# Final layer norm spread over the last expert's output, with token halves through the first output matrix

A Trainium2 kernel in raw Bass, reviewed for correctness before it was run.

## The reference

~~~python
import numpy as np
import jax
import jax.numpy as jnp
def _softmax(x, axis=-1):
    return jax.nn.softmax(x, axis=axis)
def _gelu(x):
    return jax.nn.gelu(x, approximate=True)
def _silu(x):
    return jax.nn.silu(x)
def _sigmoid(x):
    return jax.nn.sigmoid(x)
def _layernorm(x, axis=-1, eps=1e-05):
    m = jnp.mean(x, axis=axis, keepdims=True)
    v = jnp.var(x, axis=axis, keepdims=True)
    return (x - m) / jnp.sqrt(v + eps)
def _scatter_add(tgt, idx, src, axis=0):
    return tgt.at[idx].add(src)
def _segment_sum(src, seg, n):
    return jax.ops.segment_sum(src, seg, n)
kernel_name = 'mk_gnn_ffn_d1_gnn_r16_8578fa'
def setup_inputs(seed: int=0):
    np.random.seed(seed)
    _w = jnp.asarray
    def _rec_inputs():
        import jax
        import jax.numpy as jnp
        _gk = jax.random.key(seed)
        x = -0.000364 + 1 * jax.random.normal(jax.random.fold_in(_gk, 1), (625, 768), jnp.float32)
        src = jax.random.randint(jax.random.fold_in(_gk, 2), (10000,), 0, 625, jnp.int32)
        dst = jax.random.randint(jax.random.fold_in(_gk, 3), (10000,), 0, 625, jnp.int32)
        _o = jnp.argsort(dst, stable=True)
        src = src[_o]
        dst = dst[_o]
        edge_type_8 = jax.random.randint(jax.random.fold_in(_gk, 12), (10000,), 0, 8, jnp.int32)
        return (x, src, dst, edge_type_8)
    x, src, dst, edge_type_8 = _rec_inputs()
    def _L0_gnn_setup():
        import jax, jax.numpy as jnp
        import numpy as np
        N, IN, OUT, R, E = (1250, 768, 768, 8, 20000)
        def _rgcn_conv(x, src, dst, etype, W, root, b):
            num_nodes = x.shape[0]
            num_rel = W.shape[0]
            x_src = x[src]
            seg = dst * num_rel + etype
            sums = jax.ops.segment_sum(x_src, seg, num_segments=num_nodes * num_rel)
            cnt = jax.ops.segment_sum(jnp.ones((src.shape[0],), dtype=x.dtype), seg, num_segments=num_nodes * num_rel)
            mean = sums / jnp.maximum(cnt, 1.0)[:, None]
            mean = mean.reshape(num_nodes, num_rel, -1)
            out = jnp.einsum('nri,rio->no', mean, W)
            return out + x @ root + b
        key = jax.random.key(seed)
        ks = jax.random.split(key, 9)
        x = jax.random.normal(ks[0], (N, IN), dtype=jnp.float32)
        edge_index = jax.random.randint(ks[1], (2, E), 0, N, dtype=jnp.int64)
        edge_type = jax.random.randint(ks[2], (E,), 0, R, dtype=jnp.int64)
        s1 = 1.0 / np.sqrt(IN)
        s2 = 1.0 / np.sqrt(OUT)
        W1 = jax.random.normal(ks[3], (R, IN, OUT), dtype=jnp.float32) * s1
        root1 = jax.random.normal(ks[4], (IN, OUT), dtype=jnp.float32) * s1
        b1 = jnp.zeros((OUT,), dtype=jnp.float32)
        W2 = jax.random.normal(ks[5], (R, OUT, OUT), dtype=jnp.float32) * s2
        root2 = jax.random.normal(ks[6], (OUT, OUT), dtype=jnp.float32) * s2
        b2 = jnp.zeros((OUT,), dtype=jnp.float32)
        return {'x': x, 'edge_index': edge_index, 'edge_type': edge_type, 'W1': W1, 'root1': root1, 'b1': b1, 'W2': W2, 'root2': root2, 'b2': b2}
    _L0_gnn_all = _L0_gnn_setup()
    _L0_gnn_in = {k: v for k, v in _L0_gnn_all.items() if k in ('W1', 'root1', 'b1', 'W2', 'root2', 'b2')}
    del _L0_gnn_all
    def _L0_ffn_setup():
        import jax, jax.numpy as jnp
        import numpy as np
        E = 16
        D = 768
        K = D // 2
        SI = 2 * D
        B, N = (8, 256)
        def _moe_mlp(x, gw, uw, dw):
            return jax.nn.silu(x @ gw) * (x @ uw) @ dw
        key = jax.random.key(seed)
        ks = jax.random.split(key, 20)
        s = lambda fan_in: 1.0 / np.sqrt(fan_in)
        inp = {}
        inp['hidden_states'] = jax.random.normal(ks[0], (B, N, D), jnp.float32)
        inp['posembed'] = jax.random.normal(ks[1], (E, D), jnp.float32)
        inp['pos_w'] = jax.random.uniform(ks[2], (D, D), jnp.float32, -s(D), s(D))
        inp['pos_b'] = jax.random.uniform(ks[3], (D,), jnp.float32, -s(D), s(D))
        inp['gate_w'] = jax.random.uniform(ks[4], (D, D), jnp.float32, -s(D), s(D))
        inp['gate_b'] = jax.random.uniform(ks[5], (D,), jnp.float32, -s(D), s(D))
        inp['eg_w'] = jax.random.uniform(ks[6], (E, K, D), jnp.float32, -s(K), s(K))
        inp['eu_w'] = jax.random.uniform(ks[7], (E, K, D), jnp.float32, -s(K), s(K))
        inp['ed_w'] = jax.random.uniform(ks[8], (E, D, D), jnp.float32, -s(D), s(D))
        inp['sg_w'] = jax.random.uniform(ks[9], (D, SI), jnp.float32, -s(D), s(D))
        inp['su_w'] = jax.random.uniform(ks[10], (D, SI), jnp.float32, -s(D), s(D))
        inp['sd_w'] = jax.random.uniform(ks[11], (SI, D), jnp.float32, -s(SI), s(SI))
        inp['ln_g'] = jnp.ones((D,), jnp.float32)
        inp['ln_b'] = jnp.zeros((D,), jnp.float32)
        inp['m1_w'] = jax.random.uniform(ks[12], (D, D), jnp.float32, -s(D), s(D))
        inp['m1_b'] = jax.random.uniform(ks[13], (D,), jnp.float32, -s(D), s(D))
        inp['m2_w'] = jax.random.uniform(ks[14], (D, D), jnp.float32, -s(D), s(D))
        inp['m2_b'] = jax.random.uniform(ks[15], (D,), jnp.float32, -s(D), s(D))
        return inp
    _L0_ffn_all = _L0_ffn_setup()
    _L0_ffn_in = {k: v for k, v in _L0_ffn_all.items() if k in ('posembed', 'pos_w', 'pos_b', 'gate_w', 'gate_b', 'eg_w', 'eu_w', 'ed_w', 'sg_w', 'su_w', 'sd_w', 'ln_g', 'ln_b', 'm1_w', 'm1_b', 'm2_w', 'm2_b')}
    del _L0_ffn_all
    return {'x': x, 'src': src, 'dst': dst, 'edge_type_8': edge_type_8, 'L0_gnn_W1': _L0_gnn_in['W1'], 'L0_gnn_root1': _L0_gnn_in['root1'], 'L0_gnn_b1': _L0_gnn_in['b1'], 'L0_gnn_W2': _L0_gnn_in['W2'], 'L0_gnn_root2': _L0_gnn_in['root2'], 'L0_gnn_b2': _L0_gnn_in['b2'], 'L0_ffn_posembed': _L0_ffn_in['posembed'], 'L0_ffn_pos_w': _L0_ffn_in['pos_w'], 'L0_ffn_pos_b': _L0_ffn_in['pos_b'], 'L0_ffn_gate_w': _L0_ffn_in['gate_w'], 'L0_ffn_gate_b': _L0_ffn_in['gate_b'], 'L0_ffn_eg_w': _L0_ffn_in['eg_w'], 'L0_ffn_eu_w': _L0_ffn_in['eu_w'], 'L0_ffn_ed_w': _L0_ffn_in['ed_w'], 'L0_ffn_sg_w': _L0_ffn_in['sg_w'], 'L0_ffn_su_w': _L0_ffn_in['su_w'], 'L0_ffn_sd_w': _L0_ffn_in['sd_w'], 'L0_ffn_ln_g': _L0_ffn_in['ln_g'], 'L0_ffn_ln_b': _L0_ffn_in['ln_b'], 'L0_ffn_m1_w': _L0_ffn_in['m1_w'], 'L0_ffn_m1_b': _L0_ffn_in['m1_b'], 'L0_ffn_m2_w': _L0_ffn_in['m2_w'], 'L0_ffn_m2_b': _L0_ffn_in['m2_b']}
def reference(x, src, dst, edge_type_8, L0_gnn_W1, L0_gnn_root1, L0_gnn_b1, L0_gnn_W2, L0_gnn_root2, L0_gnn_b2, L0_ffn_posembed, L0_ffn_pos_w, L0_ffn_pos_b, L0_ffn_gate_w, L0_ffn_gate_b, L0_ffn_eg_w, L0_ffn_eu_w, L0_ffn_ed_w, L0_ffn_sg_w, L0_ffn_su_w, L0_ffn_sd_w, L0_ffn_ln_g, L0_ffn_ln_b, L0_ffn_m1_w, L0_ffn_m1_b, L0_ffn_m2_w, L0_ffn_m2_b):
    import jax
    import jax.numpy as jnp
    def _L0_gnn_ref(x, edge_index, edge_type, W1, root1, b1, W2, root2, b2):
        import jax, jax.numpy as jnp
        import numpy as np
        N, IN, OUT, R, E = (1250, 768, 768, 8, 20000)
        def _rgcn_conv(x, src, dst, etype, W, root, b):
            num_nodes = x.shape[0]
            num_rel = W.shape[0]
            x_src = x[src]
            seg = dst * num_rel + etype
            sums = jax.ops.segment_sum(x_src, seg, num_segments=num_nodes * num_rel)
            cnt = jax.ops.segment_sum(jnp.ones((src.shape[0],), dtype=x.dtype), seg, num_segments=num_nodes * num_rel)
            mean = sums / jnp.maximum(cnt, 1.0)[:, None]
            mean = mean.reshape(num_nodes, num_rel, -1)
            out = jnp.einsum('nri,rio->no', mean, W)
            return out + x @ root + b
        src, dst = (edge_index[0], edge_index[1])
        h = _rgcn_conv(x, src, dst, edge_type, W1, root1, b1)
        h = jax.nn.relu(h)
        out = _rgcn_conv(h, src, dst, edge_type, W2, root2, b2)
        return out
    def _L0_ffn_ref(hidden_states, posembed, pos_w, pos_b, gate_w, gate_b, eg_w, eu_w, ed_w, sg_w, su_w, sd_w, ln_g, ln_b, m1_w, m1_b, m2_w, m2_b):
        import jax, jax.numpy as jnp
        import numpy as np
        E = 16
        D = 768
        K = D // 2
        SI = 2 * D
        B, N = (8, 256)
        def _moe_mlp(x, gw, uw, dw):
            return jax.nn.silu(x @ gw) * (x @ uw) @ dw
        pe = jax.nn.softmax(posembed @ pos_w + pos_b, axis=-1)
        y = _moe_mlp(hidden_states, sg_w, su_w, sd_w)
        for i in range(E):
            gate_feature = hidden_states * pe[i] @ gate_w + gate_b
            gate_weight, gate_idx = jax.lax.top_k(gate_feature, K)
            gate_weight = jax.nn.softmax(gate_weight, axis=-1)
            gathered = jnp.take_along_axis(hidden_states, gate_idx, axis=-1)
            y = y + _moe_mlp(gathered * gate_weight, eg_w[i], eu_w[i], ed_w[i])
        mu = jnp.mean(y, axis=-1, keepdims=True)
        var = jnp.mean(jnp.square(y - mu), axis=-1, keepdims=True)
        yn = (y - mu) * jax.lax.rsqrt(var + 1e-06) * ln_g + ln_b
        return jax.nn.silu(yn @ m1_w + m1_b) @ m2_w + m2_b
    edge_index = jnp.stack([src, dst])
    x = x + _L0_gnn_ref(_layernorm(x, axis=-1), edge_index, edge_type_8, L0_gnn_W1, L0_gnn_root1, L0_gnn_b1, L0_gnn_W2, L0_gnn_root2, L0_gnn_b2)
    x = x + _L0_ffn_ref(_layernorm(x, axis=-1)[None], L0_ffn_posembed, L0_ffn_pos_w, L0_ffn_pos_b, L0_ffn_gate_w, L0_ffn_gate_b, L0_ffn_eg_w, L0_ffn_eu_w, L0_ffn_ed_w, L0_ffn_sg_w, L0_ffn_su_w, L0_ffn_sd_w, L0_ffn_ln_g, L0_ffn_ln_b, L0_ffn_m1_w, L0_ffn_m1_b, L0_ffn_m2_w, L0_ffn_m2_b)[0]
    return x
_drawn_inputs = setup_inputs
def setup_inputs(seed=0):
    import zlib
    import numpy as np
    out = dict(_drawn_inputs(seed))
    spreads = {'L0_gnn_b1': (0.0, 0.1),
     'L0_gnn_b2': (0.0, 0.311),
     'L0_ffn_ln_g': (1.0, 0.6),
     'L0_ffn_ln_b': (0.0, 0.8)}
    factors = {'L0_ffn_posembed': 64.0,
     'L0_ffn_pos_w': 64.0,
     'L0_ffn_pos_b': 64.0,
     'L0_ffn_gate_w': 64.0,
     'L0_ffn_gate_b': 64.0,
     'L0_ffn_eg_w': 64.0,
     'L0_ffn_eu_w': 64.0,
     'L0_ffn_ed_w': 64.0,
     'L0_ffn_m1_b': 29.274,
     'L0_ffn_m2_b': 8.0}
    for name, (base, spread) in spreads.items():
        noise = np.random.default_rng([zlib.crc32(name.encode()), seed]).standard_normal(out[name].shape)
        drawn = base * np.exp(spread * noise) if base else spread * noise
        out[name] = jnp.asarray(drawn.astype(out[name].dtype))
    for name, factor in factors.items():
        out[name] = (out[name] * factor).astype(out[name].dtype)
    return out
~~~

## The kernel before

This version passed the check below.

Parts that the change does not touch are left out, as marked.

~~~python
import math
from contextlib import ExitStack
import concourse.bass as bass
import concourse.mybir as mybir
F32 = mybir.dt.float32
BF16 = mybir.dt.bfloat16
I32 = mybir.dt.int32
U32 = mybir.dt.uint32
ALU = mybir.AluOpType
ACT = mybir.ActivationFunctionType
AX_X = mybir.AxisListType.X
TOK, D = 625, 768
NREL, NEDGE = 8, 10000
NEXP, KTOP = 16, 384
SI = 2 * D
TP = 125
NT = TOK // TP
P = 128
KD = D // P
KK = KTOP // P
KS = SI // P
EC = 125
NC = NEDGE // EC
NB = 9
NCP = -(-NC // NB) * NB
CU = 5
HALF = D // 2
BLK, RUN = 3, 256
GRP = BLK * NT
JOINED = 448
BANK = 512
TOK_HALVES = [(0, 313), (313, 312)]
LN_EPS1, LN_EPS2 = 1e-5, 1e-6
WHOLE = 2.0 ** 23
# ... lines 35 to 55 left out
STAGES = sort_stages()
NS = len(STAGES)
FLIP = [s[0] for s in STAGES].index("flip")
JOIN = [s[0] for s in STAGES].index("join")
MASK = 2 * BANK
NMASK = 3
# ... lines 62 to 70 left out
APART = [s[:2] for s in STAGES].index(("sort", RUN // 2))
UNITS = [(s, part, parts) for s, stage in enumerate(STAGES)
         for parts in [1 if s > JOIN and comparisons(stage) <= MASK else 2] for part in range(parts)]
JOINT = [APART, STAGES.index(("sort", RUN // 2, RUN // 16))]
HALVES = [unit for unit in UNITS if unit[0] < APART]
WHOLES = [unit for unit in UNITS if APART <= unit[0] <= JOIN]
TOPS = [unit for unit in UNITS if unit[0] > JOIN]
# ... lines 78 to 85 left out
BETWEEN = merged()
WOVEN = [unit for two in zip(BETWEEN, TOPS) for unit in two] + BETWEEN[len(TOPS):]
SORTED = 2 * len(TOPS) - 1
# ... lines 89 to 107 left out
LARGE = [unit for unit in WHOLES if unit[0] < JOIN]
OPENING = Turn(HALVES + WHOLES, len(HALVES + LARGE), 0)
REGULAR = Turn(WOVEN + WHOLES, len(WOVEN + LARGE), 1, OPENING)
CLOSING = Turn(TOPS, 0, NEXP, REGULAR, NEXP - 1)
# ... lines 112 to 183 left out
def build(nc, x, src, dst, etype, gnn, ffn, out):
    y_dram = nc.dram_tensor("messages_dram", (TOK * NREL, D), F32, kind="Internal").ap()
    cinv_dram = nc.dram_tensor("inverse_count_dram", (TOK * NREL, 1), F32, kind="Internal").ap()
    x1_dram = nc.dram_tensor("residual_dram", (TOK, D), F32, kind="Internal").ap()
    def tiles(dram):
        return dram.rearrange("(t p) d -> p t d", p=TP)
    def chunks(dram):
        return dram.rearrange("(k p) n -> p k n", p=P)
    with ExitStack() as whole:
        def keep(name, shape, dt=F32):
            return whole.enter_context(nc.sbuf_tensor(name, shape, dt))
        ident = keep("ident", [P, P])
        neg_ident = keep("neg_ident", [P, P])
        ones = keep("ones", [1, P])
        zeros = keep("zeros", [1, BANK], BF16)
        pe_t = keep("pe_t", [P, KD, NEXP])
        pe_now = keep("pe_now", [P, KD])
        h_tok = keep("h_tok", [TP, NT, D])
        h_feat = keep("h_feat", [P, KD, TOK])
        xs = keep("xs", [P, 2, KD, TP])
        feat = keep("feat", [TP, NT * D])
        gate_w = keep("gate_w", [P, KD, D])
        gate_b = keep("gate_b", [1, D])
        gate_loaded = whole.enter_context(nc.semaphore("gate_loaded"))
        m1_loaded = whole.enter_context(nc.semaphore("m1_loaded"))
        graph(nc, x, src, dst, etype, gnn, ffn, tiles, chunks, y_dram, cinv_dram, x1_dram, ident, neg_ident, ones, zeros,
              pe_t, pe_now, h_tok, h_feat, xs, feat, gate_w, gate_b, gate_loaded)
        y_tok = keep("y_tok", [TP, NT, D])
        experts(nc, ffn, chunks, ident, neg_ident, ones, zeros, pe_t, pe_now, h_tok, h_feat, xs, feat, y_tok, gate_w,
                gate_b, m1_loaded)
        output(nc, ffn, tiles, chunks, ident, ones, x1_dram, y_tok, gate_w, m1_loaded, out)
def by_tile(rows):
    return [rows[:, t, :] for t in range(NT)]
def mixed_tiles(flat):
    mixed = flat.rearrange("p (i b t) -> p t b i", b=BLK, t=NT)
    return [mixed[:, t, :, :] for t in range(NT)]
def normalise(dve, link, rows, result, stats, mean_var, rstd, eps, std_asked, std_ready):
    for t in range(NT):
        for half in range(2):
            dve.bn_stats(stats[:, t, half, :], rows[:, t, half * HALF:(half + 1) * HALF])
    link(dve.engine_nop())
    for t in range(NT):
        last = dve.bn_aggr(mean_var[:, t, :], stats[:, t, :, :])
    link(last)
    dve.tensor_scalar(rstd[:, :], mean_var[:, :, 1], eps, None, ALU.add).then_inc(std_asked, 1)
    dve.wait_ge(std_ready, 1)
    link(dve.reciprocal(rstd[:, :], rstd[:, :]))
    for t in range(NT):
# ... lines 232 to 235 left out
    return last
def chain(engine, sem):
    count = [0]
    def link(instruction):
# ... lines 240 to 243 left out
def settle(engine, waits_over):
    engine.sem_inc(waits_over, 1)
def turn_tile(pe, slot, row_chunk, ident):
    for k in range(KD):
        last = pe.transpose(slot[:, k // 3, (k % 3) * TP:(k % 3 + 1) * TP], row_chunk(k), ident[0:TP, 0:TP])
    return last
def take_tile(act, h_feat, slot, t):
    return act.copy(h_feat[:, :, t * TP:(t + 1) * TP].rearrange("p (a b) c -> p a b c", a=2),
                    slot[:, :, 0:3 * TP].rearrange("p a (b c) -> p a b c", c=TP))
def normalise_tile(dve, link, row, result, stats, mean_var, rstd, eps, asked, answered):
    for half in range(2):
        last = dve.bn_stats(stats[:, half, :], row[:, half * HALF:(half + 1) * HALF])
    link(last)
    link(dve.bn_aggr(mean_var, stats))
    dve.tensor_scalar(rstd, mean_var[:, 1:2], eps, None, ALU.add).then_inc(asked, 1)
    answered()
    link(dve.reciprocal(rstd, rstd))
# ... lines 261 to 265 left out
def graph(nc, x, src, dst, etype, gnn, ffn, tiles, chunks, y_dram, cinv_dram, x1_dram, ident, neg_ident, ones, zeros, pe_t,
          pe_now, h_tok, h_feat, xs, feat, gate_w, gate_b, gate_loaded):
    with ExitStack() as ctx:
        def sb(name, shape, dt=F32):
            return ctx.enter_context(nc.sbuf_tensor(f"{name}_g", shape, dt))
        def sem(name):
            return ctx.enter_context(nc.semaphore(f"{name}_g"))
        def of_layers(name):
            return [sem(f"{name}_{layer}") for layer in range(len(gnn))]
        GU = 8
        LAST = NREL // 2 - 1
        COUNTING = NC // (2 * CU)
# ... lines 278 to 317 left out
        slots = [ctx.enter_context(nc.psum_tensor(f"ps_graph_{j}", [P, 2, BANK], F32)) for j in range(4)]
# ... lines 319 to 365 left out
        def _(sync):
            def load_relation(layer, j):
                sync.dma_start(w_rel[j][:, :, :], chunks(gnn[layer][0][j])).then_inc(w_loaded[layer][j], 16)
            def load_root(layer):
                _, root, b = gnn[layer]
                sync.dma_start(root_b[:, :], b.rearrange("(a n) -> a n", a=1)).then_inc(root_loaded[layer], 16)
                sync.dma_start(root_w[:, :, :], chunks(root)).then_inc(root_loaded[layer], 16)
            def load_gate():
                columns_of = chunks(ffn["gate_w"]).rearrange("p k (b h x) -> p k h b x", b=BLK, h=2)
# ... lines 375 to 395 left out
            for t in range(NT):
                sync.dma_start(x_tok[:, t, :], tiles(x)[:, t, :]).then_inc(x_loaded[t], 16)
            for j in range(2):
                load_relation(0, j)
            sync.dma_start(pos_e[:, :], ffn["posembed"]).then_inc(pos_loaded, 16)
            sync.dma_start(pos_b[:, :], ffn["pos_b"].rearrange("(a n) -> a n", a=1)).then_inc(pos_loaded, 16)
            sync.dma_start(pos_w[:, :, :], chunks(ffn["pos_w"])).then_inc(pos_loaded, 16)
            load_root(0)
            for layer in range(len(gnn)):
# ... lines 405 to 426 left out
            for t in range(NT):
                sync.wait_ge(x1_ready, t + 1)
                sync.dma_start(tiles(x1_dram)[:, t, :], x_tok[:, t, :]).then_inc(x1_stored, 16)
            sync.wait_ge(x1_stored, 16 * NT)
            sync.wait_ge(cinv_stored, 16)
# ... lines 432 to 497 left out
        def _(pe):
# ... lines 499 to 581 left out
            for layer in range(len(gnn)):
# ... lines 583 to 608 left out
                for t, _, count, before in spans_of(pe):
                    slot = slots[t % 4]
                    with pe.Fori(0, count) as turn:
                        for j in range(NB):
                            pe.wait_ge(row_got[layer][j], (before + turn) * 16 + 16)
                            pe.wait_ge(hot_ready[layer], (before + turn) * NB + (j + 1))
                            for half in range(2):
                                last = pe.matmul(slot[0:TP, half, 0:HALF], hot[:, j, :],
# ... lines 617 to 622 left out
                    if t >= 1:
                        pe.wait_ge(taken if layer == 0 else normed[1], t)
                        if layer == 0 and t == 1:
                            turn_pos()
# ... lines 627 to 638 left out
                    if layer == 1 and t == 4:
                        gate(2, slots[2])
                pe.wait_ge(taken if layer == 0 else normed[1], NT)
                turn_features(layer + 1, NT - 1)
                if layer == 0:
# ... lines 644 to 655 left out
        def _(act):
            def take_features(n, t):
                act.wait_ge(turned[n], t + 1)
                take_tile(act, h_feat, slots[t % 4], t).then_inc(feat_taken[n], 1)
            def std(layer, t):
                act.wait_ge(std_asked, layer * NT + t + 1)
                act.activation(rstd[:, t:t + 1], rstd[:, t:t + 1], ACT.Sqrt).then_inc(std_ready, 1)
            def take_gate(t, slot):
                for half in range(2):
# ... lines 665 to 672 left out
            for layer in range(len(gnn)):
# ... lines 674 to 677 left out
                if layer == 0:
                    for t in range(NT):
# ... lines 680 to 684 left out
                        act.activation(h_tok[:, t, :].rearrange("p (a b) -> p a b", a=2), slots[t % 4][0:TP, :, 0:HALF],
                                       ACT.Relu).then_inc(taken, 1)
                        if t >= 1:
                            take_features(1, t - 1)
# ... lines 689 to 702 left out
        def _(dve):
            link = chain(dve, dve_link)
            def edges():
# ... lines 706 to 709 left out
                dve.scalar_tensor_tensor(made[:, 1, :], edges_f[:, 2, :], float(NREL), edges_f[:, 1, :],
                                         ALU.mult, ALU.add).then_inc(edges_made, 1)
                dve.tensor_reduce(ends[:, 0:1], edges_f[:, 2, :], AX_X, ALU.min)
                link(dve.tensor_reduce(ends[:, 1:2], edges_f[:, 2, :], AX_X, ALU.max))
# ... lines 714 to 748 left out
            def invert_counts():
# ... lines 750 to 753 left out
                link(last)
                dve.reciprocal(counts[:, :], counts[:, :]).then_inc(cinv_made, 1)
            def residual(t):
                dve.wait_ge(summed[1], t + 1)
# ... lines 758 to 760 left out
                normalise_tile(dve, link, x_tok[:, t, :], mixed[t], stats[:, t, :, :], mean_var[:, t, :],
                               rstd[:, t:t + 1], LN_EPS1, std_asked, lambda: dve.wait_ge(std_ready, NT + t + 1)
                               ).then_inc(normed[1], 1)
            edges()
            make_spans()
            for t in range(NT):
                dve.wait_ge(x_loaded[t], 16)
                normalise_tile(dve, link, x_tok[:, t, :], h_tok[:, t, :], stats[:, t, :, :], mean_var[:, t, :],
                               rstd[:, t:t + 1], LN_EPS1, std_asked, lambda: dve.wait_ge(std_ready, t + 1)
                               ).then_inc(normed[0], 1)
            for layer in range(len(gnn)):
                dve.sem_inc(dve_took[layer], 1)
# ... lines 773 to 789 left out
                for t, first, count, before in spans_of(dve):
                    with dve.Fori(0, count) as turn:
                        for j in range(NB):
                            dve.wait_ge(chunk_done[layer], (before + turn) * NB + (j + 1))
                            dve.tensor_copy(idx_now[:, j:j + 1], msg_idx[:, bass.ds(chunk(first, turn, j), 1)]
                                            ).then_inc(idx_copied[layer], 1)
# ... lines 796 to 801 left out
                        dve.wait_ge(feat_taken[1], 1)
                        dve.tensor_copy(pos_t[:, :, :], ps_pos).then_inc(pos_copied, 1)
                    if layer == 1 and t >= 1:
                        residual(t - 1)
                if layer == 0:
                    dve.wait_ge(logits, 1)
                    link(dve.tensor_reduce(pe_max[:, :], ps_logit, mybir.AxisListType.XY, ALU.max))
                    dve.tensor_scalar(pe_max[:, :], pe_max[:, :], -1.0, None, ALU.mult).then_inc(pe_maxed, 1)
                    dve.wait_ge(pe_exped, 1)
                    link(dve.reciprocal(pe_sum[:, :], pe_sum[:, :]))
                    dve.tensor_scalar(pe_rows[:, :, :], pe_rows[:, :, :], pe_sum[:, :], None, ALU.mult
                                      ).then_inc(pe_scaled, 1)
                    dve.wait_ge(pe_turned, 1)
                    dve.tensor_copy(pe_t[:, :, :], ps_pe).then_inc(pe_made, 1)
            residual(NT - 1)
def experts(nc, ffn, chunks, ident, neg_ident, ones, zeros, pe_t, pe_now, h_tok, h_feat, xs, feat, y_tok, gate_w, gate_b,
            m1_loaded):
    with ExitStack() as ctx:
        def sb(name, shape, dt=F32):
            return ctx.enter_context(nc.sbuf_tensor(name, shape, dt))
        def sem(name):
            return ctx.enter_context(nc.semaphore(name))
        TURNS = [(t, 0, KK) for t in range(NT - 1)] + [(NT - 1, 0, KK - 1), (NT - 1, KK - 1, KK)]
        NTURN, NGU, NHALF = len(TURNS), KD * len(TOK_HALVES), 2 * NT
        SP = SI // KTOP
        SPF = SP // 2
        SGU = KK * len(TOK_HALVES)
        PIECE = 2 * SGU + NHALF
        PIECES = 2 * NHALF
        NSET, NKEPT = 3, 2
        AHEAD = NT - 1
        NIN, NEARLY, NLATE = NTURN + 2 * NGU, 2 * AHEAD, NHALF - 2 * AHEAD
        PER_TURN = NIN + 2 * NHALF
        OPEN_BASE = PIECES + NHALF
        SECOND_BASE = OPEN_BASE + PIECE
        SECOND_IN = SECOND_BASE + NEARLY + PIECE
        LOOP_BASE = SECOND_IN + NIN + NLATE
        LAST_BASE = LOOP_BASE + (NEXP - 3) * PER_TURN
        LAST_IN = LAST_BASE + NHALF + PIECE
        CLOSE_BASE = LAST_IN + NIN + NHALF
        END_BASE = CLOSE_BASE + PIECE
        assert PER_TURN % 2 == SECOND_BASE % 2 == SECOND_IN % 2 == LOOP_BASE % 2 == LAST_IN % 2 == END_BASE % 2 == 0
        assert (SPF, SP) == (2, 4)
        PAUSED = 3 * KK * HALF
        EXPS = SORTED + 2
        INVERT = EXPS + NT + 3
        SCALE = INVERT + 1
        BEGIN = SCALE + NT - 1
        def is_set(e, t):
            return t < AHEAD and not (isinstance(e, int) and e == 0)
        def before(e, of_expert, of_piece):
            done = SPF if not isinstance(e, int) or e < NEXP - 2 else SPF + 1 if e == NEXP - 2 else SP
            return e * of_expert + done * of_piece
# ... lines 855 to 879 left out
        mask_ps = ctx.enter_context(nc.psum_tensor("mask_ps", [P, NMASK * MASK], F32))
        slot_ps = ctx.enter_context(nc.psum_tensor("slot_ps", [P, 2 * BANK], F32))
        slots = [slot_ps[:, j * BANK:(j + 1) * BANK] for j in range(2)]
        last_keys = key_top[:, :].rearrange("p (j t) -> p j t", t=NT)
        last_pays = pay_top[:, :].rearrange("p (j t) -> p j t", t=NT)
        gu_loaded, down_loaded, loads_sent = sem("gu_loaded"), sem("down_loaded"), sem("loads_sent")
        filled, emptied = sem("filled"), sem("emptied")
        xs_ready, pe_now_ready, feat_ready = sem("xs_ready"), sem("pe_now_ready"), sem("feat_ready")
        hid_ready, y_added = sem("hid_ready"), sem("y_added")
        primed, seeded, maxed, minned, mask_made = (sem("primed"), sem("seeded"), sem("maxed"), sem("minned"),
                                                    sem("mask_made"))
        bias_set, bias_ready, slots_primed = sem("bias_set"), sem("bias_ready"), sem("slots_primed")
        kept_keys, kept_pays = sem("kept_keys"), sem("kept_pays")
        pay_copied, moved, pays_done, pay_set = sem("pay_copied"), sem("moved"), sem("pays_done"), sem("pay_set")
        pays_added, pays_taken = sem("pays_added"), sem("pays_taken")
        sort_waits, pool_waits = sem("sort_waits"), sem("pool_waits")
        max_ready, exp_ready, inv_ready = sem("max_ready"), sem("exp_ready"), sem("inv_ready")
        weighted, u_ready = sem("weighted"), sem("u_ready")
        block = ctx.enter_context(nc.Block())
        def in_banks(view):
            if len(view.shape) != 3 or view.shape[1] % 2 or columns(view) <= BANK:
                return view
            return view.rearrange("p (two r) x -> p two r x", two=2)
        def part_in_banks(view, turn, u):
            s, part, parts = turn.units[u]
            if s == APART:
                quarters = view.rearrange("p n (two x) -> p n two x", two=2)
                half = quarters.shape[3] // 2
                return quarters[:, :, :, part * half:part * half + half]
            view = part_of(view, part, parts)
            return view if s < JOIN else in_banks(view)
        def fewer(view, turn, u):
            part = turn.units[u][1]
            rows = view[:, part * 128:min(part * 128 + 128, JOINED - RUN), :]
# ... lines 914 to 993 left out
        PAUSE = (nothing, (), [PAUSED])
# ... lines 995 to 998 left out
        def down_parts(nf):
            return [[KK * HALF] * (nf // KK)] * NHALF
        def halves_of(parts, tiles=range(NT)):
            return [(t, half, parts[2 * t + half]) for t in tiles for half in range(2)]
        def asked(flag, parts):
# ... lines 1004 to 1017 left out
        def _(sync):
# ... lines 1019 to 1048 left out
            settle(sync, loads_sent)
            sync.dma_start(gate_w[:, :, :], chunks(ffn["m1_w"])).then_inc(m1_loaded, 16)
            load_piece(2, LAST_BASE + NHALF, LAST_BASE + NHALF)
            load_expert(NEXP - 2, LAST_BASE + NHALF + 2 * SGU, LAST_IN + NIN)
# ... lines 1053 to 1055 left out
        def _(pe):
            def room(n):
                pe.wait_ge(emptied, n - 1)
            def turn_tile(n, bank, e, t, first, last_k, part):
                pe.wait_ge(u_ready, e * NT + (t + 1))
                room(n)
# ... lines 1062 to 1092 left out
            def down(n, bank, t, half, nf, down_w, loads, hids, part):
                if part == 0:
                    if hids is not None:
                        pe.wait_ge(hid_ready, hids + 1)
                        pe.wait_ge(down_loaded, loads * 16)
                    room(n)
# ... lines 1099 to 1101 left out
                if part == nf // KK - 1:
                    last.then_inc(filled, 1)
            def gate_products(e, base, tiles=range(NT)):
                return [(gate, (base + n, n % 2, e, t, half), parts) for n, (t, half, parts) in
                        enumerate(halves_of(gate_parts, tiles))]
# ... lines 1107 to 1114 left out
            def expert_in(e, base):
                turns = [(turn_tile, (base + n, n % 2, e, *place), parts)
                         for n, (place, parts) in enumerate(zip(TURNS, turn_parts))]
                return turns + hiddens(base + NTURN, base + NTURN, u_feat, KK, KD,
                                       lambda f: lambda bank, k: w_exp[:, bank * KK + k, f * P:(f + 1) * P],
                                       before(e, 1, 1) + 1)
            def expert_out(e, base):
                return downs(base, KD, w_exp, before(e, 1, 1) + 1, before(e, NGU, SGU) + NGU)
            def piece_in(q, base):
# ... lines 1124 to 1172 left out
        def _(pool):
# ... lines 1174 to 1229 left out
            def weigh(e, t):
                pool.wait_ge(exp_ready, e * NT + (t + 1))
                pool.tensor_tensor(mlp_in[:, t, :], mlp_in[:, t, :], last_pays[:, 0:KTOP, t],
                                   ALU.mult).then_inc(weighted, 1)
            def features_sorted(turn, i, u):
                pool.wait_ge(pays_done, turn.done("units", i, u))
                pool.wait_ge(pays_taken, turn.done("sums", i, u))
            def sort(turn, i, todo):
                for u in range(turn.n):
# ... lines 1239 to 1256 left out
            def begin_gate(e):
                set_pe(e)
                for t in range(2):
                    scale(e, t)
            pool.memset(y_tok[:, :, :], 0.0).then_inc(y_added, 1)
            pool.wait_ge(y_added, 1)
            pool.sem_inc(hid_ready, 1)
            pool.sem_inc(pe_now_ready, 1)
# ... lines 1265 to 1286 left out
        def _(act):
            def turned(n, bank, ys, t, first, last):
                if t == 0:
                    act.wait_ge(y_added, ys + 1)
                act.wait_ge(filled, n + 1)
                act.copy(u_feat[:, first:last, t * TP:(t + 1) * TP],
                         slots[bank][:, 0:(last - first) * TP].rearrange("p (k c) -> p k c", c=TP)).then_inc(emptied, 1)
            def mixed(n, bank, pair_n, hids, f, first, count):
                act.wait_ge(filled, n + 1)
                if bank == 0:
                    act.wait_ge(hid_ready, hids + max(pair_n, 1))
                    act.activation(hid[:, f, first:first + count], slots[0][:, 0:count], ACT.Silu).then_inc(emptied, 1)
                else:
                    act.copy(up_act[:, pair_n % 2, 0:count], slots[1][:, 0:count]).then_inc(emptied, 1)
# ... lines 1301 to 1328 left out
            def summed(n, bank, ys, t, half):
                act.wait_ge(filled, n + 1)
                act.wait_ge(y_added, ys + max(2 * t + half, 1))
                act.copy(y_part[:, half, :], slots[bank][0:TP, 0:HALF]).then_inc(emptied, 1)
            def gate_products(e, base, tiles=range(NT)):
                return [(take_feat, (base + n, n % 2, e, t, half), parts) for n, (t, half, parts) in
                        enumerate(halves_of(gate_parts, tiles))]
# ... lines 1336 to 1342 left out
            def expert_in(e, base):
                turns = [(turned, (base + n, n % 2, before(e, NHALF, NHALF), *place), parts)
                         for n, (place, parts) in enumerate(zip(TURNS, turn_parts))]
                return turns + hiddens(base + NTURN, KK, KD, before(e, NGU, SGU))
            def expert_out(e, base):
                return downs(base, KD, before(e, NHALF, NHALF))
            def piece_in(q, base):
# ... lines 1350 to 1352 left out
            def piece(q, base):
                return piece_in(q, base) + [PAUSE] + piece_out(q, base)
            def now(products):
                for work, args, _ in products:
                    work(*args)
# ... lines 1358 to 1374 left out
            def copy_pays(turn, i, u):
# ... lines 1376 to 1378 left out
                act.wait_ge(pays_done, turn.done("units", i, turn.needs[u]))
                act.wait_ge(pays_taken, turn.done("sums", i, turn.needs[u]))
                first, second, larger, smaller = payloads(turn, u)
                if s == JOIN:
# ... lines 1383 to 1386 left out
            def exponentials(e, t):
                act.activation(mlp_in[:, t, :], last_keys[:, 0:KTOP, t], ACT.Exp,
                               bias=neg_max[:, t:t + 1], accum_out=exp_sum[:, t:t + 1]).then_inc(exp_ready, 1)
            def keys_sorted(turn, i, e, u):
                act.wait_ge(maxed, turn.done("units", i, u))
# ... lines 1392 to 1441 left out
                    REGULAR, with_biases(expert_out(i - 2, base) + gate_products(i + 1, base + NHALF, range(AHEAD))),
                    with_biases(expert_in(i - 1, base + (NHALF + NEARLY))
                                + gate_products(i + 1, base + (NHALF + NEARLY + NIN), range(AHEAD, NT))), 1), REGULAR)
            sort(REGULAR, NEXP - 1, beside_all(
                REGULAR, expert_out(NEXP - 3, LAST_BASE) + 2 * [PAUSE] + piece(2, LAST_BASE + NHALF),
                [PAUSE] + expert_in(NEXP - 2, LAST_IN) + [PAUSE] + expert_out(NEXP - 2, LAST_IN + NIN), 1), CLOSING)
            sort(CLOSING, NEXP, beside(CLOSING, piece_in(3, CLOSE_BASE), 1, 1, CLOSING.n - 3))
            keys_sorted(CLOSING, NEXP, NEXP - 1, CLOSING.n)
            for t in range(NT):
                exponentials(NEXP - 1, t)
            now(piece_out(3, CLOSE_BASE))
            act.wait_ge(inv_ready, NEXP)
            for t in range(NT):
                scale(NEXP - 1, t)
            now(expert_in(NEXP - 1, END_BASE))
            now(expert_out(NEXP - 1, END_BASE + NIN))
        @block.vector
        def _(dve):
            def larger_keys(turn, i, u):
                s, part, _ = turn.units[u]
                dve.wait_ge(seeded, turn.done("units", i, u + 1))
                if s == JOIN:
                    if turn is not OPENING:
                        dve.wait_ge(mask_made, turn.done("units", i, SORTED + 1))
                elif s > 0:
                    dve.wait_ge(mask_made, turn.done("units", i, turn.needs[u]))
                elif turn is not OPENING:
                    dve.wait_ge(maxed, turn.done("units", i, 0))
                    dve.wait_ge(minned, turn.done("minima", i, 0))
                if s == FLIP or (s == 0 and turn is not OPENING):
                    dve.wait_ge(kept_keys, i)
# ... lines 1473 to 1482 left out
            def first_pays(turn, i, u):
# ... lines 1484 to 1491 left out
                elif s == FLIP:
                    dve.wait_ge(pays_done, turn.done("units", i, turn.needs[u]))
                    dve.wait_ge(pays_taken, turn.done("sums", i, turn.needs[u]))
                    dve.wait_ge(kept_pays, i * NKEPT)
                    settle(dve, sort_waits)
                    dve.copy_predicated(larger, mask_of(turn, u), second).then_inc(pays_done, 1)
                else:
                    dve.wait_ge(pay_copied, turn.done("moves", i, u + 1))
                    if turn.shared[u]:
                        dve.wait_ge(pays_added, turn.done("sums", i, u + 1))
                    settle(dve, sort_waits)
                    dve.copy_predicated(larger, mask_of(turn, u), second).then_inc(moved, 1)
# ... lines 1504 to 1519 left out
            def top_key(turn, i, u):
                dve.wait_ge(maxed, turn.done("units", i, u))
                dve.tensor_scalar(neg_max[:, :], key_top[:, 0:NT], -1.0, None, ALU.mult).then_inc(max_ready, 1)
            def invert(e):
                dve.wait_ge(exp_ready, e * NT + NT)
                dve.reciprocal(exp_sum[:, :], exp_sum[:, :]).then_inc(inv_ready, 1)
            def sort(turn, i, following):
                for u in range(1, turn.streams):
# ... lines 1528 to 1554 left out
                    smaller_keys(turn, i, u)
                    first_pays(turn, i, u - 1)
                second_pays(turn, i, turn.n - 2)
                first_pays(turn, i, turn.n - 1)
                second_pays(turn, i, turn.n - 1)
            larger_keys(OPENING, 0, 0)
            smaller_keys(OPENING, 0, 0)
            sort(OPENING, 0, REGULAR)
            sort(REGULAR, 1, REGULAR)
            for i in range(2, NEXP - 1):
                sort(REGULAR, i, REGULAR)
            sort(REGULAR, NEXP - 1, CLOSING)
            close(CLOSING, NEXP)
            top_key(CLOSING, NEXP, CLOSING.n)
            invert(NEXP - 1)
def output(nc, ffn, tiles, chunks, ident, ones, x1_dram, y_tok, m1, m1_loaded, out):
    with ExitStack() as ctx:
        def sb(name, shape, dt=F32):
            return ctx.enter_context(nc.sbuf_tensor(f"{name}_o", shape, dt))
        def sem(name):
            return ctx.enter_context(nc.semaphore(f"{name}_o"))
        m2 = sb("m2", [P, KD, D])
        m1_b = sb("m1_b", [P, KD])
        ln_g = sb("ln_g", [P, KD])
        ln_b = sb("ln_b", [P, KD])
        m2_b = sb("m2_b", [1, D])
        x1 = sb("x1", [TP, NT, D])
        yn = sb("yn", [TP, NT, D])
        yn_feat = sb("yn_feat", [P, KD, TOK])
        hid = sb("hid", [P, KD, TOK])
        stats = sb("stats", [TP, NT, 2, 6])
        mean_var = sb("mean_var", [TP, NT, 2])
        rstd = sb("rstd", [TP, NT])
        slots = [ctx.enter_context(nc.psum_tensor(f"ps_out_{j}", [P, 2, BANK], F32)) for j in range(2)]
        vectors_loaded, rest_loaded = sem("vectors_loaded"), sem("rest_loaded")
        normed, turned, taken, scaled = sem("normed"), sem("turned"), sem("taken"), sem("scaled")
        first_done, hid_ready, second_done, added, stored = (sem("first_done"), sem("hid_ready"), sem("second_done"),
                                                             sem("added"), sem("stored"))
        std_asked, std_ready, dve_link = sem("std_asked"), sem("std_ready"), sem("dve_link")
        block = ctx.enter_context(nc.Block())
        @block.sync
        def _(sync):
            for tile, name in ((ln_g, "ln_g"), (ln_b, "ln_b"), (m1_b, "m1_b")):
                with nc.allow_non_contiguous_dma(reason="a few hundred values"):
                    sync.dma_start(tile[:, :], ffn[name].rearrange("(k p) -> p k", p=P)).then_inc(vectors_loaded, 16)
            sync.dma_start(m2_b[:, :], ffn["m2_b"].rearrange("(a n) -> a n", a=1)).then_inc(rest_loaded, 16)
            sync.dma_start(m2[:, :, :], chunks(ffn["m2_w"])).then_inc(rest_loaded, 16)
            sync.dma_start(x1[:, :, :], tiles(x1_dram)).then_inc(rest_loaded, 16)
            for t in range(NT):
                sync.wait_ge(added, t + 1)
                sync.dma_start(out[t * TP:(t + 1) * TP, :], yn[:, t, :]).then_inc(stored, 16)
            sync.wait_ge(stored, 16 * NT)
        @block.vector
        def _(dve):
            link = chain(dve, dve_link)
            normalise(dve, link, y_tok, by_tile(yn), stats, mean_var, rstd, LN_EPS2, std_asked, std_ready).then_inc(normed, 1)
            dve.wait_ge(vectors_loaded, 16 * 3)
            dve.wait_ge(taken, NT)
            for k in range(KD):
                dve.tensor_scalar(yn_feat[:, k, :], yn_feat[:, k, :], ln_g[:, k:k + 1], ln_b[:, k:k + 1],
                                  ALU.mult, ALU.add).then_inc(scaled, 1)
            for t in range(NT):
                dve.wait_ge(second_done, t + 1)
                dve.tensor_tensor(yn[:, t, :].rearrange("p (a b) -> p a b", a=2), slots[t % 2][0:TP, :, 0:HALF],
                                  x1[:, t, :].rearrange("p (a b) -> p a b", a=2), ALU.add).then_inc(added, 1)
        @block.scalar
        def _(act):
            act.wait_ge(std_asked, 1)
            act.activation(rstd[:, :], rstd[:, :], ACT.Sqrt).then_inc(std_ready, 1)
            for t in range(NT):
                act.wait_ge(turned, t + 1)
                take_tile(act, yn_feat, slots[t % 2], t).then_inc(taken, 1)
            for f in range(KD):
                act.wait_ge(first_done, f + 1)
                for bank, (first, count) in enumerate(TOK_HALVES):
                    last = act.activation(hid[:, f, first:first + count], slots[f % 2][:, bank, 0:count], ACT.Silu,
                                          bias=m1_b[:, f:f + 1])
                last.then_inc(hid_ready, 1)
        @block.tensor
        def _(pe):
            pe.wait_ge(normed, 1)
            for t in range(NT):
                if t >= 2:
                    pe.wait_ge(taken, t - 1)
                turn_tile(pe, slots[t % 2], lambda k: yn[:, t, k * P:(k + 1) * P], ident).then_inc(turned, 1)
            pe.wait_ge(m1_loaded, 16)
            pe.wait_ge(scaled, KD)
            for f in range(KD):
                if f >= 2:
                    pe.wait_ge(hid_ready, f - 1)
                for bank, (first, count) in enumerate(TOK_HALVES):
                    for k in range(KD):
                        last = pe.matmul(slots[f % 2][:, bank, 0:count], m1[:, k, f * P:(f + 1) * P],
                                         yn_feat[:, k, first:first + count], start=(k == 0), stop=(k == KD - 1))
                last.then_inc(first_done, 1)
            pe.wait_ge(rest_loaded, 16 * 3)
            pe.wait_ge(hid_ready, KD)
            for t in range(NT):
                if t >= 2:
                    pe.wait_ge(added, t - 1)
                for half in range(2):
                    cols = slice(half * HALF, (half + 1) * HALF)
                    pe.matmul(slots[t % 2][0:TP, half, 0:HALF], ones[0:1, 0:TP], m2_b[0:1, cols], start=True, stop=False)
                    for f in range(KD):
                        last = pe.matmul(slots[t % 2][0:TP, half, 0:HALF], hid[:, f, t * TP:(t + 1) * TP], m2[:, f, cols],
                                         start=False, stop=(f == KD - 1))
                last.then_inc(second_done, 1)
FFN_NAMES = ["posembed", "pos_w", "pos_b", "gate_w", "gate_b", "eg_w", "eu_w", "ed_w", "sg_w", "su_w", "sd_w",
             "ln_g", "ln_b", "m1_w", "m1_b", "m2_w", "m2_b"]
def kernel(**inputs):
    import concourse.bacc as bacc
    import numpy as np
    from concourse.bass_utils import run_bass_kernel_spmd
    nc = bacc.Bacc("TRN2", target_bir_lowering=False, num_devices=1)
    arrays = {n: np.ascontiguousarray(a) for n, a in inputs.items()}
    args = {n: nc.dram_tensor(n, a.shape, mybir.dt.from_np(a.dtype), kind="ExternalInput").ap()
            for n, a in arrays.items()}
    out = nc.dram_tensor("out", (TOK, D), F32, kind="ExternalOutput").ap()
# ... lines 1673 to 1677 left out
~~~

## The change

The change takes most of the final layer norm off the critical path between the expert phase and the output phase. As the last expert's sums land in `y_tok`, the vector engine gathers statistics for the first four token tiles and normalises them in place, leaving the last tile's second-half statistics and that tile's normalisation for the output phase. The output phase then transposes straight from `y_tok`, scales the features per token half, and runs the first output matrix in twelve half-width products over four PSUM banks. The statistics, means and reciprocal deviations become tensors that live across both phases.

~~~diff
--- before.py
+++ after.py
@@ -208,11 +208,14 @@
         m1_loaded = whole.enter_context(nc.semaphore("m1_loaded"))
         graph(nc, x, src, dst, etype, gnn, ffn, tiles, chunks, y_dram, cinv_dram, x1_dram, ident, neg_ident, ones, zeros,
               pe_t, pe_now, h_tok, h_feat, xs, feat, gate_w, gate_b, gate_loaded)
         y_tok = keep("y_tok", [TP, NT, D])
+        stats = keep("y_stats", [TP, NT, 2, 6])
+        mean_var = keep("y_mean_var", [TP, NT, 2])
+        rstd = keep("y_rstd", [TP, NT])
         experts(nc, ffn, chunks, ident, neg_ident, ones, zeros, pe_t, pe_now, h_tok, h_feat, xs, feat, y_tok, gate_w,
-                gate_b, m1_loaded)
-        output(nc, ffn, tiles, chunks, ident, ones, x1_dram, y_tok, gate_w, m1_loaded, out)
+                gate_b, m1_loaded, stats, mean_var, rstd)
+        output(nc, ffn, tiles, chunks, ident, ones, x1_dram, y_tok, gate_w, m1_loaded, stats, mean_var, rstd, out)
 def by_tile(rows):
     return [rows[:, t, :] for t in range(NT)]
 def mixed_tiles(flat):
     mixed = flat.rearrange("p (i b t) -> p t b i", b=BLK, t=NT)
@@ -813,10 +816,14 @@
                                       ).then_inc(pe_scaled, 1)
                     dve.wait_ge(pe_turned, 1)
                     dve.tensor_copy(pe_t[:, :, :], ps_pe).then_inc(pe_made, 1)
             residual(NT - 1)
+def half_stats(dve, y_tok, stats, t, half):
+    return dve.bn_stats(stats[:, t, half, :], y_tok[:, t, half * HALF:(half + 1) * HALF])
+def tile_normed(dve, y_tok, mean_var, rstd, t):
+    return dve.tensor_scalar(y_tok[:, t, :], y_tok[:, t, :], mean_var[:, t, 0:1], rstd[:, t:t + 1], ALU.subtract, ALU.mult)
 def experts(nc, ffn, chunks, ident, neg_ident, ones, zeros, pe_t, pe_now, h_tok, h_feat, xs, feat, y_tok, gate_w, gate_b,
-            m1_loaded):
+            m1_loaded, stats, mean_var, rstd):
     with ExitStack() as ctx:
         def sb(name, shape, dt=F32):
             return ctx.enter_context(nc.sbuf_tensor(name, shape, dt))
         def sem(name):
@@ -894,8 +901,9 @@
         pays_added, pays_taken = sem("pays_added"), sem("pays_taken")
         sort_waits, pool_waits = sem("sort_waits"), sem("pool_waits")
         max_ready, exp_ready, inv_ready = sem("max_ready"), sem("exp_ready"), sem("inv_ready")
         weighted, u_ready = sem("weighted"), sem("u_ready")
+        std_asked, std_ready, norm_link = sem("std_asked"), sem("std_ready"), sem("norm_link")
         block = ctx.enter_context(nc.Block())
         def in_banks(view):
             if len(view.shape) != 3 or view.shape[1] % 2 or columns(view) <= BANK:
                 return view
@@ -1453,9 +1461,13 @@
             act.wait_ge(inv_ready, NEXP)
             for t in range(NT):
                 scale(NEXP - 1, t)
             now(expert_in(NEXP - 1, END_BASE))
-            now(expert_out(NEXP - 1, END_BASE + NIN))
+            sums = expert_out(NEXP - 1, END_BASE + NIN)
+            now(sums[0:NHALF - 2])
+            act.wait_ge(std_asked, 1)
+            act.activation(rstd[:, 0:NT - 1], rstd[:, 0:NT - 1], ACT.Sqrt).then_inc(std_ready, 1)
+            now(sums[NHALF - 2:])
         @block.vector
         def _(dve):
             def larger_keys(turn, i, u):
                 s, part, _ = turn.units[u]
@@ -1566,9 +1578,25 @@
             sort(REGULAR, NEXP - 1, CLOSING)
             close(CLOSING, NEXP)
             top_key(CLOSING, NEXP, CLOSING.n)
             invert(NEXP - 1)
-def output(nc, ffn, tiles, chunks, ident, ones, x1_dram, y_tok, m1, m1_loaded, out):
+            link = chain(dve, norm_link)
+            added = 1 + before(NEXP - 1, NHALF, NHALF)
+            for t in range(NT - 1):
+                for half in range(2):
+                    dve.wait_ge(y_added, added + 2 * t + half + 1)
+                    last = half_stats(dve, y_tok, stats, t, half)
+                link(last)
+                last = dve.bn_aggr(mean_var[:, t, :], stats[:, t, :, :])
+            link(last)
+            dve.tensor_scalar(rstd[:, 0:NT - 1], mean_var[:, 0:NT - 1, 1], LN_EPS2, None, ALU.add).then_inc(std_asked, 1)
+            dve.wait_ge(std_ready, 1)
+            link(dve.reciprocal(rstd[:, 0:NT - 1], rstd[:, 0:NT - 1]))
+            for t in range(NT - 1):
+                tile_normed(dve, y_tok, mean_var, rstd, t)
+            dve.wait_ge(y_added, added + NHALF - 1)
+            link(half_stats(dve, y_tok, stats, NT - 1, 0))
+def output(nc, ffn, tiles, chunks, ident, ones, x1_dram, y_tok, m1, m1_loaded, stats, mean_var, rstd, out):
     with ExitStack() as ctx:
         def sb(name, shape, dt=F32):
             return ctx.enter_context(nc.sbuf_tensor(f"{name}_o", shape, dt))
         def sem(name):
@@ -1581,12 +1609,12 @@
         x1 = sb("x1", [TP, NT, D])
         yn = sb("yn", [TP, NT, D])
         yn_feat = sb("yn_feat", [P, KD, TOK])
         hid = sb("hid", [P, KD, TOK])
-        stats = sb("stats", [TP, NT, 2, 6])
-        mean_var = sb("mean_var", [TP, NT, 2])
-        rstd = sb("rstd", [TP, NT])
         slots = [ctx.enter_context(nc.psum_tensor(f"ps_out_{j}", [P, 2, BANK], F32)) for j in range(2)]
+        tiles_of = [-(-(first + count) // TP) for first, count in TOK_HALVES]
+        halves = [(f, side) for side in range(2) for f in range(KD)]
+        quarters = [slots[n // 2 % 2][:, n % 2, :] for n in range(4)]
         vectors_loaded, rest_loaded = sem("vectors_loaded"), sem("rest_loaded")
         normed, turned, taken, scaled = sem("normed"), sem("turned"), sem("taken"), sem("scaled")
         first_done, hid_ready, second_done, added, stored = (sem("first_done"), sem("hid_ready"), sem("second_done"),
                                                              sem("added"), sem("stored"))
@@ -1606,51 +1634,62 @@
             sync.wait_ge(stored, 16 * NT)
         @block.vector
         def _(dve):
             link = chain(dve, dve_link)
-            normalise(dve, link, y_tok, by_tile(yn), stats, mean_var, rstd, LN_EPS2, std_asked, std_ready).then_inc(normed, 1)
+            t = NT - 1
+            link(half_stats(dve, y_tok, stats, t, 1))
+            link(dve.bn_aggr(mean_var[:, t, :], stats[:, t, :, :]))
+            dve.tensor_scalar(rstd[:, t:t + 1], mean_var[:, t, 1:2], LN_EPS2, None, ALU.add).then_inc(std_asked, 1)
+            dve.wait_ge(std_ready, 1)
+            link(dve.reciprocal(rstd[:, t:t + 1], rstd[:, t:t + 1]))
+            tile_normed(dve, y_tok, mean_var, rstd, t).then_inc(normed, 1)
             dve.wait_ge(vectors_loaded, 16 * 3)
-            dve.wait_ge(taken, NT)
-            for k in range(KD):
-                dve.tensor_scalar(yn_feat[:, k, :], yn_feat[:, k, :], ln_g[:, k:k + 1], ln_b[:, k:k + 1],
-                                  ALU.mult, ALU.add).then_inc(scaled, 1)
+            for side, (first, count) in enumerate(TOK_HALVES):
+                dve.wait_ge(taken, tiles_of[side])
+                for k in range(KD):
+                    part = yn_feat[:, k, first:first + count]
+                    dve.tensor_scalar(part, part, ln_g[:, k:k + 1], ln_b[:, k:k + 1], ALU.mult, ALU.add).then_inc(scaled, 1)
             for t in range(NT):
                 dve.wait_ge(second_done, t + 1)
                 dve.tensor_tensor(yn[:, t, :].rearrange("p (a b) -> p a b", a=2), slots[t % 2][0:TP, :, 0:HALF],
                                   x1[:, t, :].rearrange("p (a b) -> p a b", a=2), ALU.add).then_inc(added, 1)
         @block.scalar
         def _(act):
             act.wait_ge(std_asked, 1)
-            act.activation(rstd[:, :], rstd[:, :], ACT.Sqrt).then_inc(std_ready, 1)
+            act.activation(rstd[:, NT - 1:NT], rstd[:, NT - 1:NT], ACT.Sqrt).then_inc(std_ready, 1)
             for t in range(NT):
                 act.wait_ge(turned, t + 1)
                 take_tile(act, yn_feat, slots[t % 2], t).then_inc(taken, 1)
-            for f in range(KD):
-                act.wait_ge(first_done, f + 1)
-                for bank, (first, count) in enumerate(TOK_HALVES):
-                    last = act.activation(hid[:, f, first:first + count], slots[f % 2][:, bank, 0:count], ACT.Silu,
-                                          bias=m1_b[:, f:f + 1])
-                last.then_inc(hid_ready, 1)
+            for n, (f, side) in enumerate(halves):
+                first, count = TOK_HALVES[side]
+                act.wait_ge(first_done, n + 1)
+                act.activation(hid[:, f, first:first + count], quarters[n % 4][:, 0:count], ACT.Silu,
+                               bias=m1_b[:, f:f + 1]).then_inc(hid_ready, 1)
         @block.tensor
         def _(pe):
-            pe.wait_ge(normed, 1)
             for t in range(NT):
+                if t == NT - 1:
+                    pe.wait_ge(normed, 1)
                 if t >= 2:
                     pe.wait_ge(taken, t - 1)
-                turn_tile(pe, slots[t % 2], lambda k: yn[:, t, k * P:(k + 1) * P], ident).then_inc(turned, 1)
+                turn_tile(pe, slots[t % 2], lambda k: y_tok[:, t, k * P:(k + 1) * P], ident).then_inc(turned, 1)
             pe.wait_ge(m1_loaded, 16)
-            pe.wait_ge(scaled, KD)
-            for f in range(KD):
-                if f >= 2:
-                    pe.wait_ge(hid_ready, f - 1)
-                for bank, (first, count) in enumerate(TOK_HALVES):
-                    for k in range(KD):
-                        last = pe.matmul(slots[f % 2][:, bank, 0:count], m1[:, k, f * P:(f + 1) * P],
-                                         yn_feat[:, k, first:first + count], start=(k == 0), stop=(k == KD - 1))
+            pe.wait_ge(taken, NT)
+            for n, (f, side) in enumerate(halves):
+                first, count = TOK_HALVES[side]
+                if n >= 4:
+                    pe.wait_ge(hid_ready, n - 3)
+                for k in range(KD):
+                    if f == 0:
+                        pe.wait_ge(scaled, side * KD + k + 1)
+                    last = pe.matmul(quarters[n % 4][:, 0:count], m1[:, k, f * P:(f + 1) * P],
+                                     yn_feat[:, k, first:first + count], start=(k == 0), stop=(k == KD - 1))
                 last.then_inc(first_done, 1)
             pe.wait_ge(rest_loaded, 16 * 3)
-            pe.wait_ge(hid_ready, KD)
+            pe.wait_ge(hid_ready, 2 * KD - 2)
             for t in range(NT):
+                if t == 1:
+                    pe.wait_ge(hid_ready, 2 * KD)
                 if t >= 2:
                     pe.wait_ge(added, t - 1)
                 for half in range(2):
                     cols = slice(half * HALF, (half + 1) * HALF)
~~~

## The check

The check is the build for the chip, then a run in the instruction-level simulator with its race detector on. The run must end, and the outputs must be finite and agree with the reference within bounds. The ways it can end:

A. it passes
B. a data race: two accesses to the same memory (SBUF, PSUM or DRAM) that nothing orders, a PSUM bank conflict among them
C. a semaphore race: a wait that different increments can meet, or an increment or clear that is not ordered with a wait and can change what the wait sees
D. deadlock or hang: instructions wait on each other for ever, whether the build finds the cycle, the simulator stops, or the run times out
E. NaN or inf turns up in an output or on the way
F. wrong values: finite, but they differ from the reference by more than the check allows
G. a read of memory that was never written or still holds another tile's data, or an access out of bounds
H. the build refuses the kernel: no space, an operand or instruction that the hardware rules do not allow, or a check of the builder such as low-precision accumulation
I. the chip stops the program with an error

## The review, before the run

**`y_added` counts.** The memset of `y_tok` gives 1. `before(NEXP - 1, NHALF, NHALF)` is 15·10 + 4·10 = 190, so `added` is 191. Half (t, half) of the last expert lands at 191 + 2t + half + 1, which is the value waited for.
- The existing scalar wait `ys + max(2 * t + half, 1)` agrees. It needs the add two halves back, at 1 + 190 + (i − 1).
- The closing wait `added + NHALF - 1` = 200 covers index 8, which is tile 4, half 0.

**In-place norm in the expert phase.** `tile_normed` writes tiles 0–3 only after the waits up to 199. The remaining adds touch tile 4 only.
- `stats` to `bn_aggr` goes through `link(last)`, and `mean_var` to `tensor_scalar` through the `link` after the loop.
- `rstd` passes to the scalar engine by `std_asked`, returns by `std_ready`, and the reciprocal is linked.
- Each earlier unlinked instruction precedes a linked one on the same engine, as in `normalise_tile`.

**Deadlock.** The scalar engine stops at `std_asked` after `sums[0:NHALF - 2]`, which is halves 0–7. The vector engine needs exactly those eight adds, and each follows a copy already made. The tensor engine's last two products pass `room`, which asks only for the copies of halves 6 and 7, already made. The vector engine has no other work after `invert(NEXP - 1)`, so nothing in the last expert waits on it.

**Block boundary.** The output phase reads tiles 0–3 on the tensor engine, and tile 4 half 1 on the vector engine, without a wait. The passing version already read all of `y_tok` this way after the expert block, so the block's end must order the engines. The last `link` also completes the vector work first.

**Transposes.** Tiles 0–3 need no `normed`; tile 4 waits for it. Slot reuse still waits on `taken, t - 1`. The scalar engine's first wait, `std_asked`, depends on vector work only.

**Token halves.** `tiles_of` is [3, 5]. Side 0 covers columns 0–312, inside tiles 0–2 (0–374). The scalar engine may meanwhile write columns 375–624. These are disjoint bytes, though the two access patterns interleave over k.
- `scaled` reaches 6 for side 0 and 12 for side 1.
- The waits at f = 0 are 1..6 and then 7..12, and later f inherit them.

**PSUM.** Each of the four `quarters` is one full bank, so `start` clears only its own.
- `pe.wait_ge(taken, NT)` frees both slots from the transposes.
- From n = 4, `hid_ready, n - 3` means activation n − 4 has read the bank.
- Tile 0 of the second product overwrites slot 0, last used by n = 8 and 9; the wait for 10 covers both. It needs columns 0–124 only, finished by n = 5.
- Slot 1 was last used by n = 10 and 11; t = 1 waits for 12. Tile 2 crosses column 313 and comes after that wait.

**Transitive loads.** `m1_b` reaches the scalar engine through `vectors_loaded`, `scaled` and `first_done`. `x1` is covered by `rest_loaded` before `second_done`.

**Uninitialised reads and numerics.** Tile 4's half 0 statistics are written before the block ends and half 1's in the output phase, then aggregated. `rstd` is used per written slice. `hid` is filled for all twelve (f, side). The arithmetic is the old one: add epsilon, square root, reciprocal, subtract and multiply.

**Space.** The new kept tensors cost 240 + 40 + 20 = 300 bytes per partition during the expert phase, which is crowded and whose allocations are partly hidden. The Trainium skill's SBUF page gives about 208 KiB usable. This deserves the least trust, ahead of the interleaved `yn_feat` accesses. The change also takes three more semaphores.

Chances: A 83%, B 4%, C 2%, D 2%, E 1%, F 2%, G 1%, H 4%, I 1%.

Forecast: A

## The result

The version passed the check. It also gave the right result on a Trainium2 chip.

## Which parts matter

Each of these was run through the same check:

- the change without its part at lines 1610 to 1615 (from `normalise(dve, link, y_tok, by_tile(yn), stats, mean_var, rstd, LN_EPS`) of the kernel before: deadlocked ("DeadlockException: Deadlock detected! / simulate(): machine quiescent with 51 timeline(s) still parked — deadlock: /   core 0 I-34713: parked on SemWait { wait: SyncWait { sync_type: semaphore, id: 244, ant_name: Some("added_o"), wait_mode: sem_ge_imm, wait_value: Some(1), wait_reg: None }, receive_overhead_ns: 0 }")
- the change without its part at lines 1623 to 1653 (from `act.activation(rstd[:, :], rstd[:, :], ACT.Sqrt).then_inc(std_ready, 1`) of the kernel before: failed with a data race ("PsumBankConflict: PSUM bank conflict (core 0): PE WRITE(ps_out_0) and the earlier Activation READ(ps_out_0) both use PSUM bank 0, partitions 0-31, and nothing orders them: the earlier instruction is Activation instruction #4181 and engine PE is only synchronized with Activation instructions through #4179. Two engines may not access one 2048-byte PSUM bank within the same 32-partition quadrant at the same time, reads included and whether or not their bytes overlap (here partitions 0-127 on Activation and 0-127 on PE): the bank is one single-ported RAM per")

## Why

**The eight sums before the square root.** The scalar engine runs `now(sums[0:NHALF - 2])`, which is eight sums, and then stops at `act.wait_ge(std_asked, 1)`. The vector engine raises `std_asked` after its first eight waits on `y_added`. The largest of these is 191 + 2·3 + 1 + 1 = 199, where 191 is 1 for the memset plus `before(...)` = 15·10 + 4·10. The eighth sum's add brings exactly 199. A cut one sum earlier would put that sum behind the wait that depends on it, and both engines would stop (not run).

**In-place normalisation.** `tile_normed` writes tiles 0 to 3 after the wait for 199, so all adds into them are done. Its pointer operands follow `link(dve.reciprocal(...))`. Tile 4 is left to the output phase. Its transpose alone waits for `normed`.

**The block boundary.** The output phase reads tiles 0 to 3 on the tensor engine, and tile 4's second half on the vector engine, with no wait of its own. The kernel before read all of `y_tok` after the same boundary and passed. The race detector accepted the new readers too.

**The count of `scaled`.** The tensor engine asks for `side * KD + k + 1`, up to 12, and the new vector loop raises `scaled` 2·6 times. The run with the old vector code at lines 1610 to 1615 shows why the two must match.
- In the old code the vector engine raises `scaled` six times, then waits for `second_done`.
- In the new code the tensor engine asks for 7 at n = 6 (side 1, f = 0, k = 0). That comes before any `second_done`.
- No instruction supplies the seventh increment. The vector engine therefore never passes `second_done`, and no `added` comes.
- The printed parked wait, `added_o` at 1, is downstream of this. The other parked timelines are not printed, so the root is read from the code.

**The transpose banks.** Formerly `scaled` followed `taken, NT`, so `pe.wait_ge(scaled, KD)` also proved that the scalar engine had emptied both slots. Now side 0 is scaled after `tiles_of[0]` = 3 takes, so its `scaled` proves only those. The new `pe.wait_ge(taken, NT)` supplies the rest.

The run with the old scalar and tensor code at lines 1623 to 1653 supports this.
- The old tensor code waits for at most `taken` 3, in the trip t = 4. Its `scaled, KD` is met after three takes, so it is ordered only after the take of tile 2.
- Tile 3 is in `slots[1]` and tile 4 in `slots[0]`. The reported conflict is on `ps_out_0`, bank 0, against a scalar instruction numbered two past the last synchronised one. That fits the take of tile 4 against the product f = 0.

**Half-width products.** From n = 4, `hid_ready, n - 3` proves that activation n − 4 has read the bank. The wait for 10 frees slot 0 (n = 8 and 9), and the wait for 12 at t = 1 frees slot 1 (n = 10 and 11). Moving that second wait to t = 2 would let tile 1's sums overwrite banks still being read (not run).

**Token halves.** Side 0 ends at column 312, inside tile 2. Rounding `tiles_of` down would give 2, and nothing would then order the scaling of columns 250 to 312 after their take (not run).

**Not settled.** Each run took out a whole region, so no single wait was removed alone. In the second run the tensor code also transposed `yn`, which the new vector code does not fill before that point. The conflict stopped the run, and nothing shows what those values would have done. No run took out the expert-phase part. That the new kept tensors fit is shown by the build, not by the printed code.

## On a chip

A simulator pass does not by itself show how close the chip's table-based `ACT.Sqrt` comes to the reference. The Trainium skill's page on ScalarE activation LUTs gives sqrt a loose error budget and advises measuring. Here the chip run gave the right result, so that was close enough for these inputs.

## The review in hindsight

The forecast was right. The steps that decided it were the counts: 199 on `y_added` against eight sums, twelve increments of `scaled` against waits up to 12, and the bank reuse through `quarters`.

One step was right but thin. The review named space as the least trusted place, then the interleaved `yn_feat` accesses. It gave the slot hand-over a single line: "`pe.wait_ge(taken, NT)` frees both slots from the transposes."

That line is correct, but it does not say why the wait became necessary. Moving `scaled` forward to `tiles_of[0]` = 3 takes removed an ordering that the old `pe.wait_ge(scaled, KD)` had carried. The run with the old scalar and tensor code failed just there. Comparing the old `dve.wait_ge(taken, NT)` with the new `dve.wait_ge(taken, tiles_of[side])` shows it before any run.

## What to carry to other kernels

When a change lets a producer signal earlier, list everything the old signal proved besides its own data. Here `scaled` also proved that the PSUM slots were empty, and once it came after three takes a separate wait on `taken` had to replace that. When a stage is split into halves, recount increments and waits on both sides together, because a consumer asking for 12 from a producer that gives 6 hangs. Guard PSUM reuse by bank, as the skill's PSUM page advises.
